# A change to a kernel

A Trainium2 kernel in raw Bass. Each change is traced through the code before it is run; then its result is given, and at the end why.

## The inputs

From the reference program:

~~~python
kernel_name = 'mk_adaln_attn_ffn_d1_seqx_r8_7fe160'
~~~

The reference program's inputs, by name, type and shape:

~~~text
x: float32 [128, 32, 512]
itok_B_0_15: int32 [128]
itok_B_8_3872: int32 [128]
L0_cond_weights: float32 [16, 32, 32]
L0_attn_Wq_c: float32 [192, 512]
L0_attn_bq_c: float32 [192]
L0_attn_Wq_up: float32 [6144, 192]
L0_attn_bq_up: float32 [6144]
L0_attn_Wkv_c: float32 [128, 512]
L0_attn_bkv_c: float32 [128]
L0_attn_Wkv_up: float32 [8192, 64]
L0_attn_bkv_up: float32 [8192]
L0_attn_Wo: float32 [512, 128]
L0_attn_bo: float32 [512]
L0_cond2_log_dt: float32 [32]
L0_cond2_C: float32 [32, 64, 2]
L0_cond2_log_A_real: float32 [32, 64]
L0_cond2_A_imag: float32 [32, 64]
L0_cond2_D: float32 [32]
L0_ffn_qweight: int32 [512, 384]
L0_ffn_weight_scale: float32 [512, 1]
L0_ffn_weight_zero_point: float32 [512, 1]
L0_ffn_bias: float32 [512]
~~~

## The kernel

This version passes the check below. Parts that the changes do not touch are left out, as marked.

~~~python
from contextlib import ExitStack
import math
import concourse.bass as bass
from concourse import mybir
F32 = mybir.dt.float32
F32R = mybir.dt.float32r
I32 = mybir.dt.int32
ALU = mybir.AluOpType
ACT = mybir.ActivationFunctionType
AX = mybir.AxisListType
P = 128
B, C, T = 128, 32, 512
NH = 32
QL, KVL, NOPE, ROPE, VH = 192, 64, 128, 64, 128
# ... lines 15 to 17 left out
TT = T // P
QUADS = NH // 4
NPAIR = NH // 2
SCALE = 1.0 / math.sqrt(QH)
HALF = T // 2
SB = 16
ST = SB * C
HT = ST // 2
NS = B // SB
GH = NH // 2
GP = GH // 2
NU = 2 * NS
# ... lines 30 to 38 left out
LA, LC = 16, 32
KPAD = 127
KROW = KPAD + T + 1
# ... lines 42 to 50 left out
def f(ap):
    return ap.bitcast(F32)
# ... lines 53 to 56 left out
    chain(dve.scalar_tensor_tensor(out=x, in0=k, scalar=-LN2_HI, in1=x, op0=ALU.mult, op1=ALU.add))
    chain(dve.scalar_tensor_tensor(out=x, in0=k, scalar=-LN2_LO, in1=x, op0=ALU.mult, op1=ALU.add))
    chain(dve.tensor_scalar(poly, x, 1.0 / math.factorial(8), None, ALU.mult))
    for c in range(7, 3, -1):
        chain(dve.scalar_tensor_tensor(out=poly, in0=poly, scalar=1.0 / math.factorial(c), in1=x,
                                       op0=ALU.add, op1=ALU.mult))
def exp_ended(dve, chain, x, k, e2, poly):
    for c in range(3, 0, -1):
        chain(dve.scalar_tensor_tensor(out=poly, in0=poly, scalar=1.0 / math.factorial(c), in1=x,
                                       op0=ALU.add, op1=ALU.mult))
# ... lines 67 to 69 left out
    chain(dve.scalar_tensor_tensor(out=k, in0=poly, scalar=1.0, in1=two_k, op0=ALU.add, op1=ALU.mult))
    chain(dve.tensor_tensor(poly, poly, two_k, ALU.mult))
    chain(dve.scalar_tensor_tensor(out=poly, in0=two_k, scalar=-1.0, in1=poly, op0=ALU.add, op1=ALU.add))
# ... lines 73 to 75 left out
    for part in (PI_HI, PI_MID, PI_LO):
        chain(dve.scalar_tensor_tensor(out=theta, in0=k, scalar=-part, in1=theta, op0=ALU.mult, op1=ALU.add))
# ... lines 78 to 81 left out
class Map:
    def __init__(self, nc):
        self.nc, self.at = nc, -(-nc.sbuf_base // 32) * 32
    def room(self, nbytes):
        at, self.at = self.at, self.at + nbytes
        return at
# ... lines 88 to 92 left out
def build(nc, d, out):
    mem = Memory(nc)
    scratch_taps = nc.dram_tensor("taps_scratch", (C, KROW), F32, kind="Internal").ap()
    ps = mem.ctx.enter_context(nc.psum_tensor("ps", [P, 8, 512], F32))
# ... lines 97 to 99 left out
    HC = 8
    ident = t("ident", [P, P])
    columns = t("columns", [P, 8])
    bq_c, bkv_c, bv_sum, l_pos = columns[:, 0:2], columns[:, 2:3], columns[:, 3:4], columns[:, 4:5]
# ... lines 104 to 109 left out
    block_of = t("block_of", [P, 4])
    row_of = t("row_of", [P, B // 4], mybir.dt.uint32)
# ... lines 112 to 129 stand in the diff
    qt_at = m.room(32 * KB)
    zh_at = m.room(16 * KB)
    zl_at = m.room(16 * KB)
    sc_at = m.room(8 * KB)
# ... lines 134 to 146 stand in the diff
    o_sum = t("o_sum", [VH, C, B], at=o_at)
    qt = t("qt", [P, GH, ST], at=qt_at)
    z_high = t("z_high", [P, 4, GP, P], F32R, at=zh_at)
    z_low = t("z_low", [P, 4, GP, P], F32R, at=zl_at)
    pT = t("pT", [P, 4, 2, GP, C], at=zl_at + 8 * KB)
# ... lines 152 to 167 left out
    wc_raw = t("wc_raw", [P, 3, T], at=qt_at)
# ... lines 169 to 176 left out
        at = small_at[0]
        small_at[0] += -(-4 * math.prod(shape[1:]) // 32) * 32
        assert small_at[0] <= zl_at - 128
        return t(name, shape, dt, at=at)
# ... lines 181 to 191 left out
    taps = theta[0:LA, :, 0:LC]
    turns = o_sum[:, :, 48:64].rearrange("p (h x) c -> p h x c", x=4)
# ... lines 194 to 200 stand in the diff
    mask = t("mask", [P, TT, B], at=wcT_at + 8 * KB)
# ... lines 202 to 223 stand in the diff
    x1T = [t(f"x1T{n}", [P, TT, B], at=qt_at + (12 + 2 * n) * KB) for n in range(2)]
    y = [t(f"y{n}", [P, TT, B], at=qt_at + (16 + 2 * n) * KB) for n in range(2)]
    y_high = [t(f"y_high{n}", [P, TT, B], F32R, at=qt_at + (20 + 2 * n) * KB) for n in range(2)]
    y_low = [t(f"y_low{n}", [P, TT, B], F32R, at=qt_at + (24 + 2 * n) * KB) for n in range(2)]
    y_sum = [t(f"y_sum{n}", [B, 1], at=wcT_at + 11 * KB + 128 + 32 * n) for n in range(2)]
    res = [t(f"res{n}", [B, T], at=(qt_at + (28 + 2 * n) * KB if n < 2 else h_at)) for n in range(3)]
    weight_names = ("wc_in wq_in0 wq_in1 wk_in wv_in bias_in cond_in ident_ready const_ready wcT_ready wcT_high_done "
                    "wcT_done lat_ready lat_done fold_ready fold_high fold_done wvT_ready wvT_high_done wvT_done "
# ... lines 232 to 238 stand in the diff
                  "decay_go decay_done pool_step gf_ready taps_ready taps_done taps_stored").split()
    ffn_names = "ffn_in wo_in len_in one_ready row_in wf_ready wfT_ready wfT_done c_done oh_early ol_early woT_ready woT_high_done woT_done".split()
# ... lines 241 to 243 left out
    gather_in = [mem.sem(f"gather_in{n}") for n in range(2)]
    ring_x = [mem.sem(f"ring_x{n}") for n in range(RX)]
# ... lines 246 to 256 stand in the diff
    LAST = NU - 1
    LAG = 3
    flat = lambda ap: ap.rearrange("p b a n -> p (b a n)")
# ... lines 260 to 266 stand in the diff
    by_h = lambda n, hs: parT[:, n, hs].unsqueeze(2).unsqueeze(3).broadcast_to([P, HC, 4, LA])
    by_l = lambda tile: tile[:].rearrange("p (x c) -> p x c", x=4).unsqueeze(1).broadcast_to([P, HC, 4, LA])
    th_of = lambda hs: theta[:, hs, :].rearrange("p h (x c) -> p h x c", x=4)
# ... lines 270 to 276 left out
    with nc.Block() as block:
        @block.sync
        def _(sp):
# ... lines 280 to 286 stand in the diff
            sp.dma_start(wk[:], wkv[0:NOPE]).then_inc(s["wk_in"], 16)
            sp.dma_start(x_in1[:], x_v[:, 2:4, :]).then_inc(s["x1_loaded"], 16)
            wq = d["L0_attn_Wq_up"].rearrange("(h n) c -> n h c", h=NH)
            for n in range(2):
                hs = slice(n * NH // 2, (n + 1) * NH // 2)
                pairs = slice(n * NPAIR // 2, (n + 1) * NPAIR // 2)
                arrived = (s["wq_in0"], s["wq_in1"])[n]
                sp.dma_start(wq_nope[:, hs, 0:QL], wq[0:NOPE, hs]).then_inc(arrived, 16)
# ... lines 295 to 297 left out
            sp.dma_start(wv[:], wkv[NOPE:NOPE + VH]).then_inc(s["wv_in"], 16)
# ... lines 299 to 303 left out
            def load_latent(k):
                sp.wait_ge(s["ct_done"], 2 * k + 2)
# ... lines 306 to 436 left out
            def chain(ins):
                steps[0] += 1
                ins.then_inc(s["pool_step"], 1)
                pool.wait_ge(s["pool_step"], steps[0])
            def prob_low(u, n):
                pool.wait_ge(s["ph_done"], 4 * u + n + 1)
                pool.tensor_tensor(pT_low_of(u, n), pT_of(u, n), f(pT_high_of(u, n)), ALU.subtract).then_inc(s["pl_done"], 1)
# ... lines 444 to 510 left out
        def _(pe):
# ... lines 512 to 531 left out
            def project(i):
# ... lines 533 to 538 left out
                for k, out_ in ((0, ps[:, BX, 0:HT]), (1, ps[:, BX, HT:2 * HT]), (2, ps[:, BZ, 0:HT])):
                    for tt in range(TT):
                        if k == 0 and tt % 2 == 0:
                            pe.wait_ge(s["h_low_done"], 2 * i + tt // 2 + 1)
                        mm = three(out_, wcT_high[:, tt, k, :], wcT_low[:, tt, k, :],
# ... lines 544 to 548 left out
            def turn_latent(i):
                pe.wait_ge(s["kv_done"], i + 1)
                if i >= 1:
                    pe.wait_ge(s["ct_done"], i)
                for g in range(2):
                    o = (i % 2) * HT + g * P
                    mm = pe.transpose(ps[:, BZ + 1, g * P:(g + 1) * P], kv[:, o:o + P], ident[:])
                mm.then_inc(s["ct_ready"], 1)
            def products(g):
                if g == 0:
                    pe.wait_ge(s["wq_in0"], 48)
                if g == 1:
                    pe.wait_ge(s["q_done"], 4)
# ... lines 562 to 570 left out
                for j in range(4):
                    h, half = 4 * g + j, 64 * (j % 2)
                    mm = pe.matmul(ps[half:half + 64, LAT_BANK[g], (j // 2) * (QL + 1):(j // 2 + 1) * (QL + 1)],
                                   wk[:, h, :],
                                   wq_nope[:, h, :], start=True, stop=True)
# ... lines 576 to 593 stand in the diff
                    pe.wait_ge(s["wv_in"], 16)
# ... lines 595 to 598 left out
                for p in range(4 * n, 4 * n + 4):
                    mm = pe.transpose(ps[:, BX, (p % 4) * P:(p % 4 + 1) * P],
                                      wv[:, 2 * p:2 * p + 2, :].rearrange("v h c -> v (h c)"), ident[:])
                mm.then_inc(s["wvT_ready"], 1)
            def turned_par():
                pe.wait_ge(s["par_ready"], 1)
                pe.wait_ge(s["lat_done"], QUADS)
                pe.wait_ge(s["mb_done"], 2 * QUADS)
                for n in range(4):
                    mm = pe.transpose(ps[:, BO, n * C:(n + 1) * C], par[:, n, :], ident[0:C, 0:C])
                mm.then_inc(s["par_turned"], 1)
            def fold(u, j0, j1):
                k, g = u // 2, u % 2
                if j0 == 0:
                    pe.wait_ge(s["q_high_done"], 4 * k + 4)
                    if u >= 2:
# ... lines 615 to 649 stand in the diff
                    tok = slice((4 * n + b) * C, (4 * n + b + 1) * C)
                    for half in range(2):
                        row = 64 * (b % 2) + 32 * half
                        mm = pe.matmul(ps[row:row + 32, SBANK[n], (b // 2) * 256:(b // 2 + 1) * 256],
                                       kv[:, tok], qt[:, half:GH:2, tok], start=True, stop=True)
                mm.then_inc(s["s_ready"], 1)
            def scores_half(h, n):
                pe.wait_ge(s["qt_done"], GH * LAST + 8 * h + 8)
                if n == 0 and h == 0:
                    pe.wait_ge(s["wfT_done"], 2 * TT)
                if n == 0 and h == 1:
                    pe.wait_ge(s["s_taken"], 4 * NU)
                    pe.wait_ge(s["zl_done"], 8 * LAST)
                for b in range(4):
                    tok = slice((4 * n + b) * C, (4 * n + b + 1) * C)
                    for half in range(2):
                        row = 64 * (b % 2) + 32 * half
                        col = 256 * h + 128 * (b // 2)
                        mm = pe.matmul(ps[row:row + 32, LAST_SBANK[n], col:col + 128], kv[:, tok],
                                       qt[:, 8 * h + half:8 * h + 8:2, tok], start=True, stop=True)
                mm.then_inc(s["s_ready"], 1)
            def value_block(banks, n, parts):
                for b in range(2):
                    cols = slice(b * 256, (b + 1) * 256)
                    for r, (x, p_) in enumerate(parts(b)):
                        for e in range(2):
                            rows = slice(64 * e, 64 * e + 64)
                            mm = pe.matmul(ps[:, banks[e], cols], c_tok[rows, x, 2 * n + b, :], p_[rows],
                                           start=(r == 0), stop=(r == 2))
                mm.then_inc(s["z_ready"], 1)
            def values_late(n):
                if n == 0:
                    pe.wait_ge(s["c_loaded"], 128 * NS)
                    pe.wait_ge(s["o_done"], 2 * (NS - 1))
                if n == 1:
                    pe.wait_ge(s["s_taken"], 4 * LAST + 4)
                if n == 3:
                    pe.wait_ge(s["zl_done"], 8 * (LAST - 1) + 2)
                pe.wait_ge(s["pl_done"], 4 * (LAST - 1) + n + 1)
                wide = lambda tile, b: tile[:, n, b].rearrange("p a n -> p (a n)")
                value_block(LATE_ZBANK[n], n, lambda b: ((0, wide(pT_high, b)), (1, wide(pT_high, b)), (0, wide(pT_low, b))))
            def values_last(n):
                if n == 0:
                    pe.wait_ge(s["s_taken"], 4 * NU + 4)
                if n == 3:
                    pe.wait_ge(s["zl_done"], 8 * LAST + 1)
                    pe.wait_ge(s["woT_done"], 1)
                pe.wait_ge(s["pl_done"], 4 * NU + n + 1)
                high = lambda b: pT_high_last[:, n, :, b]
                value_block(ZBANK[n], n, lambda b: ((0, high(b)), (1, high(b)), (0, pT_low_last[:, n, :, b])))
# ... lines 700 to 714 stand in the diff
                    if u == 8:
                        pe.wait_ge(s["taps_done"], 2)
                pe.wait_ge(s["pl_done"], 4 * u + n + 1)
                wide = lambda tile, b: tile[:, n, b].rearrange("p a n -> p (a n)")
                value_block(ZBANK[n], n, lambda b: ((0, wide(pT_high, b)), (1, wide(pT_high, b)), (0, wide(pT_low, b))))
            def output(u, n):
                k, g = u // 2, u % 2
                if n == 0:
                    pe.wait_ge(s["zl_done"], 8 * u + 8)
# ... lines 724 to 727 left out
                for a in (2 * n, 2 * n + 1):
                    p = GP * g + a
                    mm = three(ps[:, BO, :], wvT_high[:, p, :], wvT_low[:, p, :],
                               z_high[:, :, a, :], z_low[:, :, a, :], p == 0, p == NPAIR - 1)
                if n == 3:
                    mm.then_inc(s["out_done"], 1)
            def tap_products(n):
                pe.wait_ge(s["gf_ready"], 1)
                if n == 0:
                    pe.wait_ge(s["q_done"], 20)
                else:
                    pe.wait_ge(s["taps_done"], 1)
                for h in range(16 * n, 16 * n + 16):
                    mm = pe.matmul(ps[0:LA, BX, (h % 16) * LC:(h % 16 + 1) * LC], g_t[:, h, :],
                                   theta[:, h, 2 * LA:NL], start=True, stop=True)
# ... lines 743 to 752 stand in the diff
                for n in range(TT):
                    mm = pe.transpose(ps[:, BX, n * P:(n + 1) * P], wo_raw[:, n, :], ident[:])
                mm.then_inc(s["woT_ready"], 1)
            def first_mixing(i):
                for g in (2 * i, 2 * i + 1):
                    pe.wait_ge(s["chooser_ready"], g + 1)
                    for k in range(4):
                        mm = pe.matmul(ps[:, CHOSEN_BANK[i], C * g:C * g + C], chooser[g][:, k, :], cond_w[:, k, :],
                                       start=(k == 0), stop=(k == 3))
                    mm.then_inc(s["first_mix"], 1)
# ... lines 763 to 765 left out
            pe.wait_ge(s["wc_in"], 64)
            for m_ in range(3):
                for t_ in range(TT):
                    mm = pe.transpose(ps[:, BS + m_, t_ * P:(t_ + 1) * P], wc_raw[:, m_, t_ * P:(t_ + 1) * P], ident[:])
                mm.then_inc(s["wcT_ready"], 1)
# ... lines 771 to 795 left out
            for n in range(4):
# ... lines 797 to 808 stand in the diff
                    turned_par()
                for n in range(4):
# ... lines 811 to 816 stand in the diff
                i = u + 1
                if u % 2 == 1 and i < 2 * NS:
# ... lines 819 to 873 left out
            def turned(c):
# ... lines 875 to 880 left out
                for t_ in range(TT):
                    mm = pe.transpose(ps[:, 2 + q, t_ * P:(t_ + 1) * P], x1[q][:, t_ * P:(t_ + 1) * P], ident[:])
                mm.then_inc(s["b_ready"], 1)
            def convolved(c):
# ... lines 885 to 889 left out
                for e in range(TT):
                    mm = pe.matmul(ps[:, 4 + q, e * P:T], toep[c % R][:, e * P:(e + 1) * P],
# ... lines 892 to 894 left out
            def projected(c):
# ... lines 896 to 904 left out
                for k in range(TT):
                    for part in (y_high[q], y_low[q]):
                        first, last = k == 0 and part is y_high[q], k == TT - 1 and part is y_low[q]
                        pe.matmul(ps[:, 6, 0:HALF], part[:, k, :], wfT_a[:, k, :], start=first, stop=last)
                        mm = pe.matmul(ps[:, 7, 0:HALF + 2], part[:, k, :], wfT_b[:, k, :], start=first, stop=last)
                mm.then_inc(s["f_ready"], 1)
# ... lines 911 to 920 left out
        def _(act):
            col = lambda ap: ap.rearrange("(p a) -> p a", a=1)
            act.dma_start(cond_all[:], d["itok_B_0_15"].partition_broadcast(P)).then_inc(s["cond_in"], 16)
            act.dma_start(cond_w[:], d["L0_cond_weights"].rearrange("(k s) c e -> (s c) k e", k=4)).then_inc(s["cond_in"], 16)
            act.dma_start(bq_raw[:], d["L0_attn_bq_up"].rearrange("(h n) -> h n", h=NH)).then_inc(s["bias_in"], 16)
# ... lines 926 to 932 stand in the diff
                    act.wait_ge(s["h_ready"], 2 * i + n + 1)
                    act.copy(h_high[:, 2 * n:2 * n + 2, :].rearrange("p a n -> p (a n)"),
                             ps[:, BT + n, :]).then_inc(s["h_high_done"], 1)
            def projected(i):
                cols = slice((i % 2) * HT, (i % 2 + 1) * HT)
# ... lines 938 to 946 stand in the diff
            def latent(i):
                act.wait_ge(s["ct_ready"], i + 1)
                if i >= 2:
                    act.wait_ge(s["c_loaded"], 128 * (i // 2))
                act.copy(ctok[:, 0, 2 * (i % 2):2 * (i % 2) + 2, :],
                         ps[:, BZ + 1, 0:2 * P].rearrange("p (g c) -> p g c", g=2)[:, :, 0:64]).then_inc(s["ct_high_done"], 1)
            def lat_taken(g):
                act.wait_ge(s["lat_ready"], g + 1)
                if g >= 2:
                    act.wait_ge(s["fold_ready"], g - 1)
# ... lines 957 to 966 stand in the diff
                               ACT.Sin).then_inc(s["turn_sin"], 1)
            def decay_exp(c):
                act.wait_ge(s["decay_go"], c + 1)
                act.activation(turns, turns, ACT.Exp).then_inc(s["decay_done"], 1)
            def fold(u, j0, j1):
                if u == 0 and j0 == 0:
                    act.wait_ge(s["wcT_ready"], 3)
                    act.wait_ge(s["taps_stored"], 16)
                    act.wait_ge(s["bias_done"], 2)
                for j in range(j0, j1):
                    h = GH * (u % 2) + j
# ... lines 978 to 984 stand in the diff
                act.activation(sc_of(u, n), sc_of(u, n), ACT.Exp, scale=SCALE).then_inc(s["exp_done"], 1)
            def prob(u, n):
# ... lines 987 to 989 left out
                act.copy(pT_high_of(u, n), pT_of(u, n)).then_inc(s["ph_done"], 1)
            def values(u, n):
                act.wait_ge(s["z_ready"], 4 * u + n + 1)
                if u == 0 and n == 0:
                    act.wait_ge(s["fold_ready"], QUADS)
# ... lines 995 to 1041 left out
            for g in range(4):
# ... lines 1043 to 1046 left out
                act.copy(wvT_high[:, 4 * g:4 * g + 4, :].rearrange("p a n -> p (a n)"),
                         ps[:, BX, :]).then_inc(s["wvT_high_done"], 1)
# ... lines 1049 to 1060 left out
            fold(1, 13, 15)
            prob(0, 3)
            fold(1, 15, 16)
# ... lines 1064 to 1070 stand in the diff
                    fold(u, 4, 8)
                    prob(u - 1, 1)
                    fold(u, 8, 12)
# ... lines 1074 to 1077 left out
                elif u >= 3:
# ... lines 1079 to 1098 left out
                    fold(u, 12, 14)
                    prob(u - 1, 3)
                    fold(u, 14, 16)
                    if u == 7:
# ... lines 1103 to 1108 stand in the diff
                i = u + 1
                if u % 2 == 1 and i < 2 * NS:
# ... lines 1111 to 1186 left out
        def _(dve):
            rows = lambda u, n: sc_of(u, n).rearrange("p (r c) -> p r c", c=C)
# ... lines 1189 to 1193 left out
            def chain(ins):
                steps[0] += 1
                ins.then_inc(s["step"], 1)
                dve.wait_ge(s["step"], steps[0])
            def mixed_low(i):
                for n in range(2):
                    dve.wait_ge(s["h_high_done"], 2 * i + n + 1)
                    dve.tensor_tensor(h_low[:, 2 * n:2 * n + 2, :].rearrange("p a n -> p (a n)"), ps[:, BT + n, :],
                                      f(h_high[:, 2 * n:2 * n + 2, :].rearrange("p a n -> p (a n)")),
                                      ALU.subtract).then_inc(s["h_low_done"], 1)
# ... lines 1204 to 1224 stand in the diff
                dve.transpose(sc_of(u, n), score_piece(u, n)).then_inc(s["s_taken"], 1)
            def below_max(u, n):
                dve.wait_ge(s["s_taken"], 4 * u + n + 1)
                dve.tensor_reduce(stat(u, n), rows(u, n), AX.X, ALU.max).then_inc(s["max_done"], 1)
                dve.wait_ge(s["max_done"], 4 * u + n + 1)
                dve.tensor_tensor(rows(u, n), rows(u, n), wide(u, n), ALU.subtract).then_inc(s["sub_done"], 1)
            def normalised(u, n):
                dve.wait_ge(s["exp_done"], 4 * u + n + 1)
                dve.tensor_reduce(stat(u, n), rows(u, n), AX.X, ALU.add).then_inc(s["sum_done"], 1)
# ... lines 1234 to 1236 left out
                dve.tensor_tensor(rows(u, n), rows(u, n), wide(u, n), ALU.mult).then_inc(s["norm_done"], 1)
                dve.wait_ge(s["norm_done"], 4 * u + n + 1)
                if n == 0 and 1 <= u < LAST:
                    dve.wait_ge(s["out_done"], u)
                if n == 0 and u == LAST:
                    dve.wait_ge(s["wfT_ready"], TT)
                dve.transpose(pT_of(u, n), sc_of(u, n)).then_inc(s["turn_done"], 1)
            def values(u, n):
                banks = LATE_ZBANK[n] if u == LAST - 1 else ZBANK[n]
                for e in range(2):
                    dve.wait_ge(s["zh_done"], 8 * u + 2 * n + e + 1)
# ... lines 1248 to 1254 stand in the diff
                chain(dve.scalar_tensor_tensor(out=tu, in0=th, scalar=INV_2PI, in1=by_l(quarter), op0=ALU.mult,
# ... lines 1256 to 1265 stand in the diff
                chain(dve.tensor_scalar(th, th, -PI_IN, PI_IN, ALU.max, ALU.min))
                dve.sem_inc(s["turn_go"], 1)
            def bias_part(g):
                dve.wait_ge(s["lat_done"], g + 1)
                for e in range(2):
                    dve.tensor_copy(m_bias[0:64, 4 * g + e:4 * g + 4:2],
                                    ps[64 * e:64 * e + 64, LAT_BANK[g], QL:2 * QL + 2:QL + 1]).then_inc(s["mb_done"], 1)
            def values_low(n):
                dve.wait_ge(s["wvT_high_done"], n + 1)
                dve.tensor_tensor(wvT_low[:, 4 * n:4 * n + 4, :].rearrange("p a n -> p (a n)"), ps[:, BX, :],
                                  f(wvT_high[:, 4 * n:4 * n + 4, :].rearrange("p a n -> p (a n)")),
                                  ALU.subtract).then_inc(s["wvT_done"], 1)
            def taps_taken(n):
                dve.wait_ge(s["taps_ready"], n + 1)
                dve.tensor_copy(taps[:, 16 * n:16 * n + 16, :],
                                ps[0:LA, BX, :].rearrange("a (h c) -> a h c", c=LC)).then_inc(s["taps_done"], 1)
# ... lines 1282 to 1395 left out
            dve.tensor_copy(parT[:].rearrange("p a h -> p (a h)"), ps[:, BO, 0:4 * C]).then_inc(s["parT_done"], 1)
            for u in range(1, LAST):
# ... lines 1398 to 1407 stand in the diff
                    chain(dve.tensor_scalar(zr[:], zp[:], 0.0, 63.0, ALU.max, ALU.min))
                    chain(dve.tensor_scalar(zr[:], zr[:], MAGIC, None, ALU.add))
                    chain(dve.tensor_scalar(zr[:], zr[:], MAGIC, None, ALU.subtract))
                    pk = qw[:].rearrange("p t (g e) -> p t g e", e=3)
                    for k in range(TT):
                        dve.tensor_scalar(un[:, :, 0], pk[:, k, :, 0], 63, None, ALU.bitwise_and)
# ... lines 1414 to 1420 stand in the diff
                    for k in range(TT):
                        chain(dve.tensor_scalar(mask[:, k, :], len_f[:], l_pos[:, 0:1], float(P * k), ALU.subtract,
                                                ALU.is_gt))
                for n in range(4):
# ... lines 1425 to 1430 stand in the diff
                    below_max(u, 0)
# ... lines 1432 to 1438 left out
                else:
                    for n in range(4):
# ... lines 1441 to 1446 stand in the diff
                    taps_taken(1)
                    dve.wait_ge(s["taps_done"], 2)
                    dve.tensor_tensor(taps[0:1, :, 0], taps[0:1, :, 0], d_row[:], ALU.add).then_inc(s["taps_done"], 1)
# ... lines 1450 to 1535 left out
~~~

## The check

Each version is built for the chip and then run in the instruction-level simulator with its race detector on. The run must end, and the outputs must be finite and agree with the reference within bounds. A version can fail by a data race, a semaphore race, a deadlock, NaN or inf, wrong values, a read of memory that it has not written, or a refusal by the build. The simulator fills memory that was never written with NaN and refuses most reads of bytes that still belong to an earlier tile. The race detector takes semaphore waits and drains, with what follows from them, as order. Queue order serves between TensorE's matmuls and transposes, except in the row-tile case below; on another engine it does not order a compute instruction's write after an earlier compute instruction's read, whatever the distance. It also counts as data races, when nothing orders them, two engines on one PSUM bank and 32-partition quadrant, reads included; two matmuls from different row tiles of one tiling mode into one bank and quadrant; and two Pool instructions in which different Q7 cores both read or both write the same 16 partitions, the cores being counted from each operand's start partition. A wait on an engine's compute instruction covers its earlier compute instructions. Most reads of SBUF or PSUM bytes last written under another tensor's name are refused, padding included.

## Change 1, to the kernel above

~~~diff
--- before.py
+++ after.py
@@ -112,18 +112,13 @@
     gathered = [t(f"gathered{n}", [P, 2, C]) for n in range(2)]
     kv = t("kv", [P, ST])
     ctok = t("ctok", [P, 2, 4, KVL], F32R)
-    q0_high = t("q0_high", [P, ST], F32R)
-    q0_low = t("q0_low", [P, ST], F32R)
-    q1_high = t("q1_high", [P, ST], F32R)
-    q1_low = t("q1_low", [P, ST], F32R)
     KB = 1024
+    q_at = m.room(8 * KB)
     mix_at = m.room(1 * KB)
     x_at = m.room(4 * KB)
     h_at = m.room(8 * KB)
     wcT_at = m.room(12 * KB)
-    m0h_at = m.room(16 * KB)
-    m0l_at = m.room(16 * KB)
-    m1_at = m.room(16 * KB)
+    m_at = m.room(48 * KB)
     wvT_at = m.room(16 * KB)
     c_at = m.room(8 * KB)
     o_at = m.room(16 * KB)
@@ -134,13 +129,14 @@
     ph_at = m.room(8 * KB)
     mix = t("mix", [P, 2, P], at=mix_at)
     x_in = t("x_in", [P, 2, T], at=x_at)
-    h_high = t("h_high", [P, TT, HT], F32R, at=h_at)
-    h_low = t("h_low", [P, TT, HT], F32R, at=h_at + 4 * KB)
+    h_high = t("h_high", [P, TT, HT], F32R, at=qt_at + 24 * KB)
+    h_low = t("h_low", [P, TT, HT], F32R, at=qt_at + 28 * KB)
+    q_high, q_low = ([t(f"q_{part}{n}", [P, ST], F32R, at=(q_at + (2 * k + n) * 2 * KB if n < 2 else h_at + 2 * k * KB))
+                      for n in (0, 2, 1)] for k, part in enumerate(("high", "low")))
     wcT_high = t("wcT_high", [P, TT, 3, P], F32R, at=wcT_at)
     wcT_low = t("wcT_low", [P, TT, 3, P], F32R, at=wcT_at + 6 * KB)
-    m0_high = t("m0_high", [P, QUADS, 4 * P], F32R, at=m0h_at)
-    m0_low = t("m0_low", [P, QUADS, 4 * P], F32R, at=m0l_at)
-    m1 = t("m1", [P, QUADS, 4 * P], F32R, at=m1_at)
+    m_high = t("m_high", [P, NPAIR, 3, P], F32R, at=m_at)
+    m_low = t("m_low", [P, NPAIR, 3, P], F32R, at=m_at + 24 * KB)
     wvT_high = t("wvT_high", [P, NPAIR, P], F32R, at=wvT_at)
     wvT_low = t("wvT_low", [P, NPAIR, P], F32R, at=wvT_at + 8 * KB)
     c_tok = t("c_tok", [P, 2, 8, P], F32R, at=c_at)
@@ -194,7 +190,7 @@
     R, RX = 6, 10
     sc_last = t("sc_last", [P, 4, 2, 2, 4, C], at=wcT_at)
     pT_low_last = t("pT_low_last", [P, 4, 2, 2, 4, C], F32R, at=wcT_at)
-    pT_last = t("pT_last", [P, 4, 2, 2, 4, C], at=h_at)
+    pT_last = t("pT_last", [P, 4, 2, 4, C], at=h_at + 4 * KB)
     pT_high_last = t("pT_high_last", [P, 4, 2, 2, 4, C], F32R, at=ph_at)
     qw = t("qw", [P, TT, 3 * P], I32, at=wcT_at)
     un = t("un", [P, P, 4], I32, at=wcT_at + 6 * KB)
@@ -202,22 +198,21 @@
     len_i = t("len_i", [P, B], I32, at=wcT_at + 10 * KB)
     len_f = t("len_f", [P, B], at=wcT_at + 10 * KB + 512)
     zp = t("zp", [P, TT], at=wcT_at + 11 * KB)
-    wf = t("wf", [P, TT, T], at=h_at)
+    wf = [t(f"wf{n}", [P, T], at=at) for n, at in enumerate((h_at + 4 * KB, h_at + 6 * KB, x_at + 2 * KB, wcT_at))]
     wo_raw = t("wo_raw", [P, TT, VH], at=x_at)
     woT_high = t("woT_high", [VH, T], F32R, at=x_at + 2 * KB)
     zr = t("zr", [P, TT], at=wcT_at + 11 * KB + 64)
-    wfT_a = t("wfT_a", [P, TT, HALF], F32R, at=m0h_at)
-    wfT_b = t("wfT_b", [P, TT, HALF + 2], F32R, at=m0l_at)
-    s_row = t("s_row", [P, T], at=m0h_at + 4 * KB)
-    c_row = t("c_row", [P, T], at=m0h_at + 6 * KB)
-    z_row = t("z_row", [P, T], at=m0l_at + 5 * KB)
-    x_s = [t(f"x_s{n}", [B, T], at=(m1_at + n * 2 * KB if n < 4 else m0l_at + (4 + 2 * n) * KB if n < 6 else
+    wfT_a = t("wfT_a", [P, TT, HALF], F32R, at=m_at)
+    wfT_b = t("wfT_b", [P, TT, HALF + 2], F32R, at=m_at + 4 * KB)
+    s_row = t("s_row", [P, T], at=m_at + 8 * KB + 32)
+    z_row = t("z_row", [P, T], at=m_at + 32 * KB)
+    c_row = t("c_row", [P, T], at=m_at + 34 * KB)
+    x_s = [t(f"x_s{n}", [B, T], at=(m_at + (24 + 2 * n) * KB if n < 4 else m_at + (28 + 2 * n) * KB if n < 6 else
                                     zh_at + (2 * n - 12) * KB)) for n in range(RX)]
-    toep = [t(f"toep{n}", [P, T], at=(m0h_at + (8 + 2 * n) * KB if n < 4 else m0l_at + (8 + 2 * n - 8) * KB))
-            for n in range(R)]
-    bo = t("bo", [P, T], at=m1_at + 8 * KB)
-    fb = t("fb", [P, T], at=m1_at + 10 * KB)
-    woT_low = t("woT_low", [VH, T], F32R, at=m1_at + 12 * KB)
+    toep = [t(f"toep{n}", [P, T], at=m_at + (12 + 2 * n) * KB) for n in range(R)]
+    bo = t("bo", [P, T], at=m_at + 40 * KB)
+    fb = t("fb", [P, T], at=m_at + 42 * KB)
+    woT_low = t("woT_low", [VH, T], F32R, at=m_at + 44 * KB)
     x1 = [t(f"x1_{n}", [B, T], at=qt_at + n * 2 * KB) for n in range(2)]
     o_high = [t(f"o_high{n}", [VH, 4, B], F32R, at=qt_at + (4 + 2 * n) * KB) for n in range(2)]
     o_low = [t(f"o_low{n}", [VH, 4, B], F32R, at=qt_at + (8 + 2 * n) * KB) for n in range(2)]
@@ -232,7 +227,7 @@
                     "cond_step row_ready blocks_ready mix_ready delta_ready chosen_ready chooser_ready first_mix bq_turned bq_copied bias_ready bias_done mb_done "
                     "c_zero x1_loaded").split()
     attention_names = ("x_loaded c_loaded h_ready h_high_done h_low_done q_ready kv_ready "
-                       "q_high_done q_done kv_done ct_ready ct_high_done ct_done t_ready qt_done s_ready s_taken "
+                       "q_high_done q_done q_copied kv_done ct_ready ct_high_done ct_done t_ready qt_done s_ready s_taken "
                        "max_done sub_done exp_done sum_done inv_done norm_done turn_done ph_done pl_done z_ready "
                        "zh_done zl_done out_done o_done").split()
     taps_names = ("ssm_in step ssm_const zero_ready sin_go sin_done par_ready par_turned parT_done turn_go turn_sin "
@@ -246,11 +241,12 @@
     ring_toep = [mem.sem(f"ring_toep{n}") for n in range(R)]
     stored = [mem.sem(f"stored{n}") for n in range(3)]
     BT, BS, BZ, BO, BX = 0, 2, 4, 6, 7
-    ZBANK = ((BZ, BZ + 1), (BS, BS + 1), (BT, BT + 1), (BX, BZ))
+    ZBANK = ((BZ, BZ + 1), (BT, BT + 1), (BS, BS + 1), (BX, BZ))
+    FOLD_BANK = (BT, BS)
     CHOSEN_BANK = (BZ + 1, BX)
-    SBANK = (BS, BS + 1, BT, BT + 1)
+    SBANK = (BT, BT + 1, BS, BS + 1)
     LAT_BANK = (BO, BX) + (BO,) * (QUADS - 2)
-    TURN_BANK = (BS, BZ)
+    TURN_BANK = (BZ, BS) + (BZ,) * (QUADS - 2)
     FFN_BANK = (BX, BZ, BZ + 1, BX)
     LAST_SBANK = (BS, BS + 1, BZ, BZ + 1)
     LATE_ZBANK = ((BO, BX), (BS, BS + 1), (BZ, BZ + 1), (BO, BX))
@@ -260,7 +256,7 @@
     half_of = lambda tile, u, n: tile[:, n, u - LAST].rearrange("p b a n -> p (b a n)")
     piece_of = lambda tile, last, u, n: flat(tile[:, n]) if u < LAST else half_of(last, u, n)
     sc_of = lambda u, n: piece_of(sc, sc_last, u, n)
-    pT_of = lambda u, n: piece_of(pT, pT_last, u, n)
+    pT_of = lambda u, n: flat(pT[:, n]) if u < LAST else pT_last[:, n].rearrange("p b a n -> p (b a n)")
     pT_high_of = lambda u, n: piece_of(pT_high, pT_high_last, u, n)
     pT_low_of = lambda u, n: piece_of(pT_low, pT_low_last, u, n)
     EARLY = B - SB
@@ -280,7 +276,7 @@
             wq_c, wkv_c = d["L0_attn_Wq_c"], d["L0_attn_Wkv_c"]
             sp.dma_start(wc_raw[:, 0, :], wq_c[0:P, :]).then_inc(s["wc_in"], 16)
             sp.dma_start(wc_raw[0:64, 1, :], wq_c[P:QL, :]).then_inc(s["wc_in"], 16)
-            sp.dma_start(wc_raw[64:P, 1, :], wq_c[P:QL, :]).then_inc(s["wc_in"], 16)
+            sp.dma_start(wc_raw[64:P, 1, :], wq_c[0:64, :]).then_inc(s["wc_in"], 16)
             sp.dma_start(wc_raw[:, 2, :], wkv_c).then_inc(s["wc_in"], 16)
             sp.dma_start(x_in[:], x_v[:, 0:2, :]).then_inc(s["x_loaded"], 16)
             wkv = d["L0_attn_Wkv_up"].rearrange("(h n) c -> n h c", h=NH)
@@ -576,18 +572,19 @@
                 mm.then_inc(s["lat_ready"], 1)
             def turned_weights(g):
                 pe.wait_ge(s["lat_done"], g + 1)
+                if g == 0:
+                    pe.wait_ge(s["kv_done"], 2)
+                    pe.wait_ge(s["ct_done"], 2)
                 if g >= 2:
-                    pe.wait_ge(s["fold_done"], 2 * (g - 1))
-                if g == 1:
-                    pe.wait_ge(s["ct_done"], 2)
-                if g == 6:
-                    pe.wait_ge(s["s_taken"], 2)
-                a, b = TURN_BANK[g % 2], TURN_BANK[g % 2] + 1
+                    pe.wait_ge(s["fold_done"], g)
                 for p in range(2):
                     for k, src in enumerate((lat[g % 2][:, p, :], wq_rope[:, 2 * g + p, :])):
-                        for bank, cols, rows in ((a, src[:, 0:P], P), (b, src[:, P:QL], QL - P)):
-                            heads = ps[0:rows, bank, p * 256:(p + 1) * 256].rearrange("q (e n) -> q e n", e=2)
-                            mm = pe.transpose(heads[:, :, 64 * k:64 * k + 64], cols, ident[:])
+                        for c in range(3):
+                            for e in range(2):
+                                rows, part = slice(64 * e, 64 * e + 64), (c + e) % 3
+                                mm = pe.matmul(ps[rows, TURN_BANK[g] + p, c * P + 64 * k:c * P + 64 * k + 64],
+                                               src[rows, 64 * part:64 * part + 64], ident[rows, rows], start=True,
+                                               stop=True)
                 mm.then_inc(s["fold_ready"], 1)
             def values_weights(n):
                 if n == 0:
@@ -615,35 +612,48 @@
                         pe.wait_ge(s["zl_done"], 8 * (u - 1))
                     if u >= 1:
                         pe.wait_ge(s["s_taken"], 4 * u)
-                def head(j):
-                    return ps[:, BT + j % 2, :], (GH * g + j) // 4, slice((j % 4) * P, (j % 4 + 1) * P)
+                def both(j, weights, moving, c, start=False, stop=False):
+                    for e in range(2):
+                        rows = slice(64 * e, 64 * e + 64)
+                        mm = pe.matmul(ps[:, FOLD_BANK[(j // 2) % 2] + e, :], weights[rows, (GH * g + j) // 2, c, :],
+                                       moving[c][rows, :], start=start, stop=stop)
+                        if stop:
+                            mm.then_inc(s["t_ready"], 1)
                 def by_high(j):
-                    if GH * u + j >= 2:
-                        pe.wait_ge(s["qt_done"], GH * u + j - 1)
-                    out_, q, cols = head(j)
+                    if GH * u + j >= 4:
+                        pe.wait_ge(s["qt_done"], GH * u + j - 2)
                     if u < 2 and j % 4 == 0:
-                        pe.wait_ge(s["fold_done"], 2 * q + 2)
-                    pe.matmul(out_, m0_high[:, q, cols], q0_high[:], start=True, stop=False)
-                    pe.matmul(out_, m0_low[:, q, cols], q0_high[:], start=False, stop=False)
-                    pe.matmul(out_, m1[:, q, cols], q1_high[:], start=False, stop=False)
+                        pe.wait_ge(s["fold_done"], (GH * g + j) // 4 + 1)
+                    if u == 0 and j == 2:
+                        pe.wait_ge(s["fold_done"], 2)
+                    if u == LAST and j == GH // 2 + 2:
+                        pe.wait_ge(s["zl_done"], 8 * (LAST - 1) + 4)
+                    for c in (0, 2, 1):
+                        if c == 1 and g == 0 and j == 0:
+                            pe.wait_ge(s["q_copied"], 8 * k + 6)
+                        both(j, m_high, q_high, c, start=(c == 0))
+                        both(j, m_low, q_high, c)
                 def by_low(j):
-                    out_, q, cols = head(j)
-                    pe.matmul(out_, m0_high[:, q, cols], q0_low[:], start=False, stop=False)
-                    pe.matmul(out_, m1[:, q, cols], q1_low[:], start=False, stop=True).then_inc(s["t_ready"], 1)
+                    if g == 0 and j == 0:
+                        pe.wait_ge(s["q_done"], 4 * k + 4)
+                    both(j, m_high, q_low, 0)
+                    both(j, m_high, q_low, 2)
+                    if g == 0 and j == 0:
+                        pe.wait_ge(s["q_copied"], 8 * k + 8)
+                    both(j, m_high, q_low, 1, stop=True)
                 for j in range(j0, j1, 2):
-                    by_high(j)
-                    if j == 0 and g == 0:
-                        by_high(j + 1)
-                        pe.wait_ge(s["q_done"], 4 * k + 4)
+                    if g == 0 and j == 0:
+                        by_high(0)
+                        by_high(2)
+                        by_low(0)
+                        by_low(2)
+                    elif g == 1 or j > 2:
+                        by_high(j)
                         by_low(j)
-                    else:
-                        by_low(j)
-                        by_high(j + 1)
-                    by_low(j + 1)
             def scores(u, n):
                 pe.wait_ge(s["qt_done"], GH * u + GH)
                 if u == 0 and n == 0:
-                    pe.wait_ge(s["fold_done"], 2 * QUADS - 4)
+                    pe.wait_ge(s["fold_done"], QUADS - 2)
                 if u >= 1:
                     pe.wait_ge(s["zl_done"], 8 * (u - 1) + 3 + n)
                 for b in range(4):
@@ -700,15 +710,15 @@
             def values(u, n):
                 if n == 0:
                     pe.wait_ge(s["c_loaded"], 128 * (u // 2) + 128)
-                    pe.wait_ge(s["ct_done"], min(2 * NS, 2 * ((u + 1) // 2) + 2))
+                    pe.wait_ge(s["ct_done"], u + 2)
                     if u == 0:
                         pe.wait_ge(s["wvT_done"], 4)
-                        pe.wait_ge(s["fold_done"], 2 * QUADS)
+                        pe.wait_ge(s["fold_done"], QUADS)
                 if n == 1:
                     pe.wait_ge(s["s_taken"], 4 * (u + 1))
+                    pe.wait_ge(s["qt_done"], GH * (u + 2) - 2)
                 if n == 2:
                     pe.wait_ge(s["qt_done"], GH * (u + 2))
-                    pe.wait_ge(s["s_taken"], 4 * (u + 1))
                 if n == 3:
                     pe.wait_ge(s["q_done"], min(4 * NS, 4 * ((u + 1) // 2) + 4))
                     pe.wait_ge(s["zl_done"], 8 * u + 1)
@@ -743,10 +753,12 @@
                 mm.then_inc(s["taps_ready"], 1)
             def turned_ffn(k):
                 pe.wait_ge(s["wf_ready"], TT)
+                if k == 2:
+                    pe.wait_ge(s["ct_done"], 2 * NS)
                 if k == 3:
                     pe.wait_ge(s["wfT_done"], 2)
                 for n in range(TT):
-                    mm = pe.transpose(ps[:, FFN_BANK[k], n * P:(n + 1) * P], wf[:, n, k * P:(k + 1) * P], ident[:])
+                    mm = pe.transpose(ps[:, FFN_BANK[k], n * P:(n + 1) * P], wf[n][:, k * P:(k + 1) * P], ident[:])
                 mm.then_inc(s["wfT_ready"], 1)
             def turned_wo():
                 pe.wait_ge(s["wo_in"], 16)
@@ -797,12 +809,7 @@
                 scores(0, n)
             for u in range(1, LAST):
                 for j in range(4):
-                    if j == 0 and u % 2 == 0:
-                        fold(u, 0, 2)
-                        turn_latent(u + 1)
-                        fold(u, 2, 4)
-                    else:
-                        fold(u, 4 * j, 4 * j + 4)
+                    fold(u, 4 * j, 4 * j + 4)
                     if u == 1 and j < 2:
                         turned_weights(6 + j)
                 if u == 1:
@@ -811,6 +818,8 @@
                     values(u - 1, n)
                 for n in range(4):
                     scores(u, n)
+                if u % 2 == 0:
+                    turn_latent(u + 1)
                 output(u - 1, 0)
                 if u == LAST - 1:
                     turned_ffn(0)
@@ -926,7 +935,7 @@
             act.dma_start(bkv_raw[:], d["L0_attn_bkv_up"].rearrange("(h n) -> h n", h=NH)).then_inc(s["bias_in"], 16)
             act.dma_start(bq_c[:, 0:1], col(d["L0_attn_bq_c"][0:P])).then_inc(s["bias_in"], 16)
             act.dma_start(bq_c[0:64, 1:2], col(d["L0_attn_bq_c"][P:QL])).then_inc(s["bias_in"], 16)
-            act.dma_start(bq_c[64:P, 1:2], col(d["L0_attn_bq_c"][P:QL])).then_inc(s["bias_in"], 16)
+            act.dma_start(bq_c[64:P, 1:2], col(d["L0_attn_bq_c"][0:64])).then_inc(s["bias_in"], 16)
             act.dma_start(bkv_c[:], col(d["L0_attn_bkv_c"])).then_inc(s["bias_in"], 16)
             def mixed_high(i):
                 for n in range(2):
@@ -938,9 +947,9 @@
                 if i == 0:
                     act.wait_ge(s["bias_in"], 16 * 6)
                 act.wait_ge(s["q_ready"], i + 1)
-                act.activation(q0_high[:, cols], ps[:, BX, 0:HT], ACT.Identity,
+                act.activation(q_high[0][:, cols], ps[:, BX, 0:HT], ACT.Identity,
                                bias=bq_c[:, 0:1]).then_inc(s["q_high_done"], 1)
-                act.activation(q1_high[:, cols], ps[:, BX, HT:2 * HT], ACT.Identity,
+                act.activation(q_high[2][:, cols], ps[:, BX, HT:2 * HT], ACT.Identity,
                                bias=bq_c[:, 1:2]).then_inc(s["q_high_done"], 1)
                 act.wait_ge(s["kv_ready"], i + 1)
                 act.activation(kv[:, cols], ps[:, BZ, 0:HT], ACT.Identity, bias=bkv_c[:, 0:1]).then_inc(s["kv_done"], 1)
@@ -957,10 +966,9 @@
                 act.copy(lat[g % 2][:], ps[:, LAT_BANK[g], 0:2 * QL + 2].rearrange("p (a c) -> p a c", a=2)[:, :, 0:QL]
                          ).then_inc(s["lat_done"], 1)
             def weights_high(g):
-                a, b = TURN_BANK[g % 2], TURN_BANK[g % 2] + 1
                 act.wait_ge(s["fold_ready"], g + 1)
-                act.copy(m0_high[:, g, :], ps[:, a, :]).then_inc(s["fold_high"], 1)
-                act.copy(m1[0:64, g, :], ps[0:64, b, :]).then_inc(s["fold_high"], 1)
+                act.copy(m_high[:, 2 * g:2 * g + 2].rearrange("p a c n -> p a (c n)"),
+                         ps[:, TURN_BANK[g]:TURN_BANK[g] + 2, 0:3 * P]).then_inc(s["fold_high"], 1)
             def angle_sin(c):
                 act.wait_ge(s["turn_go"], c + 1)
                 act.activation(theta[:, HC * c:HC * c + HC, :], theta[:, HC * c:HC * c + HC, :],
@@ -978,7 +986,7 @@
                     if u < 2 and j % 4 == 0:
                         act.wait_ge(s["mb_done"], 2 * (h // 4) + 2)
                     act.wait_ge(s["t_ready"], GH * u + j + 1)
-                    act.activation(qt[:, j, :], ps[:, BT + j % 2, :], ACT.Identity,
+                    act.activation(qt[:, j, :], ps[:, FOLD_BANK[(j // 2) % 2] + j % 2, :], ACT.Identity,
                                    bias=m_bias[:, h:h + 1]).then_inc(s["qt_done"], 1)
             def soft(u, n):
                 act.wait_ge(s["sub_done"], 4 * u + n + 1)
@@ -1064,7 +1072,6 @@
             for u in range(1, LAST):
                 if u >= 2 and u % 2 == 0:
                     fold(u, 0, 2)
-                    latent(u + 1)
                     soft(u - 1, 3)
                     fold(u, 2, 4)
                     prob(u - 1, 0)
@@ -1103,6 +1110,8 @@
                         decay_exp(3)
                 for n in range(4):
                     values(u - 1, n)
+                if u % 2 == 0:
+                    latent(u + 1)
                 if u == 6:
                     for c in range(4):
                         angle_sin(c)
@@ -1204,21 +1213,27 @@
             def projected(i):
                 cols = slice((i % 2) * HT, (i % 2 + 1) * HT)
                 dve.wait_ge(s["q_high_done"], 2 * i + 2)
-                for k, (hi, lo) in enumerate(((q0_high, q0_low), (q1_high, q1_low))):
-                    dve.scalar_tensor_tensor(out=lo[:, cols], in0=ps[:, BX, k * HT:(k + 1) * HT],
-                                             scalar=bq_c[:, k:k + 1], in1=f(hi[:, cols]), op0=ALU.add,
+                if i >= 2 and i % 2 == 0:
+                    dve.wait_ge(s["t_ready"], GH * i)
+                crossed = ((slice(0, 64), slice(64, P), 0), (slice(64, P), slice(0, 64), 2))
+                for to, rows, k in crossed:
+                    dve.tensor_copy(q_high[1][to, cols], f(q_high[k][rows, cols])).then_inc(s["q_copied"], 1)
+                for k in range(2):
+                    dve.scalar_tensor_tensor(out=q_low[2 * k][:, cols], in0=ps[:, BX, k * HT:(k + 1) * HT],
+                                             scalar=bq_c[:, k:k + 1], in1=f(q_high[2 * k][:, cols]), op0=ALU.add,
                                              op1=ALU.subtract).then_inc(s["q_done"], 1)
+                dve.wait_ge(s["q_done"], 2 * i + 2)
+                for to, rows, k in crossed:
+                    dve.tensor_copy(q_low[1][to, cols], f(q_low[k][rows, cols])).then_inc(s["q_copied"], 1)
             def latent(i):
                 dve.wait_ge(s["ct_high_done"], i + 1)
                 g = slice(2 * (i % 2), 2 * (i % 2) + 2)
                 dve.tensor_tensor(ctok[:, 1, g, :], ps[:, BZ + 1, 0:2 * P].rearrange("p (g c) -> p g c", g=2)[:, :, 0:64],
                                   f(ctok[:, 0, g, :]), ALU.subtract).then_inc(s["ct_done"], 1)
             def weights_low(g):
-                a, b = TURN_BANK[g % 2], TURN_BANK[g % 2] + 1
-                dve.wait_ge(s["fold_high"], 2 * g + 2)
-                dve.tensor_tensor(m0_low[:, g, :], ps[:, a, :], f(m0_high[:, g, :]),
-                                  ALU.subtract).then_inc(s["fold_done"], 1)
-                dve.tensor_tensor(m1[64:P, g, :], ps[0:64, b, :], f(m1[0:64, g, :]),
+                dve.wait_ge(s["fold_high"], g + 1)
+                pair = lambda tile: tile[:, 2 * g:2 * g + 2].rearrange("p a c n -> p a (c n)")
+                dve.tensor_tensor(pair(m_low), ps[:, TURN_BANK[g]:TURN_BANK[g] + 2, 0:3 * P], f(pair(m_high)),
                                   ALU.subtract).then_inc(s["fold_done"], 1)
             def take_scores(u, n):
                 dve.wait_ge(s["s_ready"], 4 * u + n + 1)
@@ -1248,7 +1263,7 @@
                     part = lambda tile: tile[:, n].rearrange("p a (b e c) -> p e b a c", b=2, e=2)[:, e]
                     dve.tensor_tensor(part(z_low), ps[:, banks[e], :].rearrange("p (b a c) -> p b a c", b=2, a=GP),
                                       f(part(z_high)), ALU.subtract).then_inc(s["zl_done"], 1)
-            def angle(c):
+            def angle_scaled(c):
                 hs = slice(HC * c, HC * c + HC)
                 th, tu = th_of(hs), turns
                 chain(dve.tensor_tensor(th, by_h(1, hs), by_l(pos), ALU.mult))
@@ -1256,10 +1271,14 @@
                                                op1=ALU.add))
                 chain(dve.tensor_scalar(tu, tu, MAGIC, None, ALU.add))
                 chain(dve.tensor_scalar(tu, tu, MAGIC, None, ALU.subtract))
+            def angle_reduced(c):
+                th, tu = th_of(slice(HC * c, HC * c + HC)), turns
                 for part in (PI_HI, PI_MID, PI_LO):
                     chain(dve.scalar_tensor_tensor(out=th, in0=tu, scalar=-part, in1=th, op0=ALU.mult, op1=ALU.add))
                 chain(dve.scalar_tensor_tensor(out=th, in0=by_l(quarter), scalar=2 * math.pi, in1=th, op0=ALU.mult,
                                                op1=ALU.add))
+            def angle_folded(c):
+                th, tu = th_of(slice(HC * c, HC * c + HC)), turns
                 chain(dve.tensor_scalar(tu, th, INV_2PI, MAGIC, ALU.mult, ALU.add))
                 chain(dve.tensor_scalar(tu, tu, MAGIC, -2 * math.pi, ALU.subtract, ALU.mult))
                 chain(dve.tensor_tensor(th, th, tu, ALU.add))
@@ -1398,10 +1417,9 @@
                 if u == 2:
                     dve.wait_ge(s["parT_done"], 1)
                     dve.wait_ge(s["ssm_const"], 5)
-                if u % 2 == 0:
-                    latent(u + 1)
                 if 2 <= u < 6:
-                    angle(u - 2)
+                    angle_scaled(u - 2)
+                    angle_reduced(u - 2)
                 if u == LAST - 1:
                     dve.wait_ge(s["ffn_in"], 32)
                     dve.wait_ge(s["len_in"], 16)
@@ -1414,7 +1432,7 @@
                         dve.tensor_scalar(un[:, :, 1], pk[:, k, :, 0], 6, 63, ALU.logical_shift_right, ALU.bitwise_and)
                         dve.tensor_scalar(un[:, :, 2], pk[:, k, :, 1], 63, None, ALU.bitwise_and)
                         chain(dve.tensor_scalar(un[:, :, 3], pk[:, k, :, 2], 63, None, ALU.bitwise_and))
-                        chain(dve.tensor_scalar(wf[:, k, :], un[:].rearrange("p g e -> p (g e)"), zr[:, k:k + 1],
+                        chain(dve.tensor_scalar(wf[k][:], un[:].rearrange("p g e -> p (g e)"), zr[:, k:k + 1],
                                                 None, ALU.subtract))
                         dve.sem_inc(s["wf_ready"], 1)
                     chain(dve.tensor_copy(len_f[:], len_i[:]))
@@ -1425,6 +1443,8 @@
                     values(u - 1, n)
                 for n in range(4):
                     take_scores(u, n)
+                if u % 2 == 0:
+                    latent(u + 1)
                 i = u + 1
                 if u % 2 == 1 and i < 2 * NS:
                     mixed_low(i)
@@ -1441,6 +1461,8 @@
                         below_max(u, n)
                     if u == 8:
                         taps_taken(0)
+                if 2 <= u < 6:
+                    angle_folded(u - 2)
                 for n in range(4):
                     normalised(u, n)
                 if u == 8:
~~~

### Trace

1. Hunks in order.
 - Allocation: q becomes `q_high`/`q_low` lists of three. `h_high`/`h_low` move to `qt_at + 24 KB`. m becomes `m_high`/`m_low`, 24 KB each.
 - Tail tiles: `pT_last` shrinks from `[P,4,2,2,4,C]` to `[P,4,2,4,C]` at `h_at + 4 KB`. `wf` splits in four, and the FFN tiles are re-placed inside `m_at`.
 - Semaphores and banks: `q_copied` and FOLD_BANK are new; ZBANK, SBANK and TURN_BANK change.
 - `pT_of` drops the half index.
 - The second halves of `wc_raw` and `bq_c` now load rows 0:64.
 - PE: `turned_weights`, `fold`, the waits in `scores` and `values`, `turned_ffn`, and `turn_latent` placed after `scores`.
 - ACT: `projected`, `weights_high`, the fold bank, `latent` moved.
 - DVE: `projected`, `weights_low`, the split angle, `wf[k]`, `latent` moved.

2. Space. Old q tiles were 4*2 KB = 8 KB and m was 48 KB; new `q_at` is 8 KB and `m_at` 48 KB. No growth. List order `(0, 2, 1)` puts index 0 at q_at, index 2 at q_at+2 KB and index 1 at h_at; the low tiles sit at q_at+4, q_at+6 and h_at+2 KB. The six q tiles do not overlap one another.

3. Does the rotated contraction pair up? `part = (c + e) % 3`. At c=0 the rows hold parts 0,1, which is q_high[0]. At c=2 they hold 2,0, matching the new loads `wq_c[P:QL]` and `wq_c[0:64]`. At c=1 they need 1,2: `crossed` copies rows 64:P of tile 0 down and rows 0:64 of tile 2 up, giving 1,2. The algebra is right, and the bias follows the same rows.

4. Row tiles. In `both`, e=0 and e=1 go to `FOLD_BANK[...] + e`, so the banks differ. In `turned_weights` both row tiles write one bank, but on output rows 64e, which are different quadrants. The page on PSUM in the Trainium skill makes the conflict per bank and quadrant, so this is clean. Columns reach 384, inside 512.

5. `q_copied`: four increments per i. After i=2k+1 the high copies give 8k+6 and all give 8k+8, which are the two PE waits. Overwriting q_high[1] for i=2 waits `t_ready >= 32`, which is the end of fold(1). Closed.

6. Fold banks. At j=4, `qt_done >= GH*u + 2` frees pair 0, which used the same banks. ACT reads `FOLD_BANK[(j // 2) % 2] + j % 2`, matching. At u=0 the pair j=2 uses BS, which TURN_BANK[1] used; `fold_done >= 2` covers it. At LAST, j=10 uses BS, and `zl_done >= 8*14+4` covers values_late(1).

7. Values and scores banks. `values(u,1)` now uses BT; the last BT pair of fold(u+1) is j=12,13, and `GH*(u+2)-2` counts both. `scores(u,0)` writes BT after `zl_done >= 8(u-1)+3`, the e=0 read of n=1. At n=2, BS needs +5 and has +5. Closed.

8. Latent. `turn_latent(u+1)` writes BZ+1 after scores(u), which required zl_done beyond values(u-1,0), so the bank is free. `values(u,0)` waits `ct_done >= u+2`: u=2 needs 4, supplied by turn_latent(3) at the end of iteration 2. ACT runs latent after its own values work, and DVE after its own values and `take_scores`, so no cycle shows.

9. `h_high` and `h_low` over qt heads 12 to 15. The mixing for i=u+1 stands after `scores(u)` in the PE loop, and ACT waits `h_ready`; later qt writes wait `t_ready` behind project. The starting tenants of that region are in left-out lines and are not judged.

10. Tail tiles in m. fold(LAST) uses pairs 8 to 15, so bytes 12..24 KB and 36..48 KB are live. wfT_a 0..4, wfT_b 4..8+32 B, s_row to 10+32 B, x_s0-3 24..32, z_row and c_row 32..36 all lie in dead bytes. toep, x_s4/5, bo, fb and woT_low lie in live halves, as they did under the old layout.

11. `wf[3]` lies on qw bytes 0..2 KB, slices k=0,1. It is written at k=3 after chained reads. sc_last later covers it, but `scores_half(0,0)` waits `wfT_done >= 2*TT`, after all wf transposes. Closed.

12. Angle split: `turns` is columns 48:64 of o_sum, and outputs for u<6 are far below that. The chained steps keep order. Closed.

13. `pT_last`: who reads each slot before its rewrite? Before, `half_of(last, u, n)` gave LAST=15 and NU=16 separate 1 KB halves. Now `pT_last[:, n]` serves both. Reads of (15,n) are ACT's `act.copy(pT_high_of(u, n), pT_of(u, n))` and Pool's `pool.tensor_tensor(pT_low_of(u, n), pT_of(u, n), ...)` with `pl_done`. The rewrite is `dve.transpose(pT_of(16, n), sc_of(16, n))`.

14. Waits before that rewrite include `exp_done >= 64+n+1` and `norm_done`, then conditions for `1 <= u < LAST` and `u == LAST` only. For u=16 nothing names `pl_done`. Could it follow indirectly? exp_done(16,n) comes from sub_done, s_taken, then s_ready of `scores_half(1,n)`. That waits `qt_done`, `s_taken >= 64` and `zl_done >= 120`. zl_done 120 covers block 14, whose values_late waited `pl_done >= 4*14+n+1`, at most 60. Pool's block 15 gives 61 to 64.

15. PE first waits beyond 60 in `values_last(0)`, `pl_done >= 65`, which itself needs the u=16 transpose. So PE cannot carry the ordering. ACT's exp can cover ACT's own earlier copies, not Pool's subtraction. DVE's tail calls and three lines of ACT `prob` are left out; the diff leaves them unchanged, and the former layout gave no reason for a Pool wait there.

16. Weighing. The re-banking, rotation and counts close. The open place is DVE writing pT_last[n] for block 16 with no printed order after Pool's read for block 15. The detector judges by semaphores, so generous timing would not hide it. The forecast is a data race in SBUF, with the reservation that a left-out wait could order it.

Verdict before the run: it fails with a data race (chance of passing: 33 in 100).

### Result

The version failed with a data race.

~~~text
RaceCondition: Single-core race (core 0)
WRITE(pT_last_134) without proper synchronization with prior op READ(pT_last_134) which is Pool instruction #163, but this WRITE is only synchronized with Pool instructions through #162.
Prior Instruction I-848 :  PL TensorTensor wait:S[ph_done]>=61 out=[dt.float32r@pT_low_last_133_set:[[2048, 128], [1, 256]]] in=[dt.float32@pT_last_134_set:[[1024, 128], [1, 256]], dt.float32@pT_high_last_135_set:[[2048, 128], [1, 256]]] op=AluOpType.subtract  update:S[pl_done]++1
Current Instruction I-11425 : DVE StreamTranspose wait:S[norm_done]>=65 out=[dt.float32@pT_last_134_set:[[1024, 128], [1, 256]]] in=[dt.float32@sc_last_132_set+256:[[2048, 128], [1, 256]]]  update:S[turn_done]++1
~~~

## Trying a fix

Steps 13 to 16 found this fault. The message's `StreamTranspose`, waiting `norm_done` >= 65, is block 16, n = 0; Pool instruction #163, waiting `ph_done` >= 61, is block 15, n = 0. A repair can supply `pl_done` >= 61 + n before each shared `pT_last` slot is rewritten.

~~~diff
--- before.py
+++ after.py
@@ -1256,4 +1256,6 @@
                 if n == 0 and u == LAST:
                     dve.wait_ge(s["wfT_ready"], TT)
+                if u > LAST:
+                    dve.wait_ge(s["pl_done"], 4 * (u - 1) + n + 1)
                 dve.transpose(pT_of(u, n), sc_of(u, n)).then_inc(s["turn_done"], 1)
             def values(u, n):
~~~

For u = 16 the wait asks 61 to 64, exactly Pool's subtractions of block 15. Each of those waited for ACT's copy through `ph_done`, so both readers are ordered before the transpose. Block 15's transposes should precede on DVE, so a cycle looks unlikely, though the tail order on ACT and Pool is left out. The main risk is a second fault that this race hid in the re-placed tail tiles. Chance of passing: 83 in 100.

The patched version passed the check.

The pass confirms that the added wait closes the race and that the check finds no second fault or deadlock behind it; the patched version was not run on a chip. The patch cures the fault: each `pT_last` slot waits only for its own Pool read, and the smaller tile stays. It gives up some freedom, since DVE's block-16 transpose can no longer run ahead of Pool's matching block-15 subtraction. No run tested the other hunks alone.

## Why change 1 failed

The deciding rule, from the race message and the Trainium skill's architecture overview, is that engines run independently and only semaphores order them. Before the change `half_of` gave the last two blocks separate halves of `pT_last`, so this transpose needed no wait on Pool.

On a chip a late Pool would subtract from block 16's probabilities, so harm is possible; not run.

The trace in hindsight. The forecast was right. Steps 13 and 14 decided it, and their counts hold.

One phrase is wrong. Step 12 says outputs for u<6 are "far below that", but with 16 batch columns per pair of blocks, u=5 would end at column 47, next to 48. The lines that write them are left out.

Steps 8, 9, 12 and 15 rest partly on left-out call sites or region tenants. The result settles step 15's reservation: no unseen line in `prob` or the tail orders the read. The patched version's pass supports the re-banking and rotation in the simulator only.

To carry over. When a change makes two successive blocks share a slot that each had to itself, list every reader of the first block on each engine, and find for each the order before the second block's write, by a direct wait or through other waits, that covers that very read and not only the block before it.
